# Vision transformer block with class token and mixture-of-experts feed-forward layer

A Trainium2 kernel in raw Bass, and a series of changes to it. Each change is traced through the code, then its result is given.

The kernel runs one transformer block over groups of 512 patch tokens, with the QKV, gate and feed-forward weights resident in SBUF as split float32r pairs. Each engine has its own instruction stream and loops over the groups, with the last group written out after the loop; PE multiplies into eight PSUM banks, the Scalar and Vector engines evacuate and split results, Pool computes powers and low parts, and the sync queue moves data. The class token is computed once, mostly in gaps of the last group: six feed-forward rows of 384 columns pass through `bank[1]`, `bank[5]`, `bank[6]` and `bank[7]` into `c_ffn`, which reuses the memory of `xg`. Per-group `Signal` semaphores order the token work, and the counters `c_pe`, `c_act`, `c_dve` and `c_pool` order the class work.

## The inputs

The reference program's inputs, by name, type and shape:

~~~text
x: float32 [32, 3, 128, 128]
cls_tok: float32 [1, 1, 192]
L0_tok_W_proj: float32 [192, 768]
L0_tok_b_proj: float32 [192]
L0_attn_W_Q: float32 [12, 192, 64]
L0_attn_b_Q: float32 [12, 64]
L0_attn_W_K: float32 [12, 192, 64]
L0_attn_b_K: float32 [12, 64]
L0_attn_W_V: float32 [12, 192, 64]
L0_attn_b_V: float32 [12, 64]
L0_attn_W_O: float32 [12, 64, 192]
L0_attn_b_O: float32 [192]
L0_ffn_gate_weight: float32 [8, 192]
L0_ffn_gate_bias: float32 [8]
L0_ffn_w1: float32 [8, 128, 192]
L0_ffn_w2: float32 [8, 192, 128]
L0_ffn_w3: float32 [8, 128, 192]
L0_ffn_sw1: float32 [128, 192]
L0_ffn_sw2: float32 [192, 128]
L0_ffn_sw3: float32 [128, 192]
~~~

## The kernel

This version passes the check below. Parts that the changes do not touch are left out, as marked.

~~~python
from contextlib import ExitStack
import concourse.bass as bass
from concourse import mybir
F32 = mybir.dt.float32
F32R = mybir.dt.float32r
ALU = mybir.AluOpType
ACT = mybir.ActivationFunctionType
AX_X = mybir.AxisListType.X
P = 128
HUGE = 3.0e38
IGNORE = -100000.0
LN_EPS = 1e-05
SUM_EPS = 1e-06
class Signal:
    def __init__(self, sem, per_group, before=0):
        self.sem, self.per_group, self.before = sem, per_group, before
    def at(self, g, n):
        return g * self.per_group + (self.before + n)
def vit_tower(nc, xt, w_proj, w_qkv, w_o, w_gate, w_ffn, w_2, b_heads, b_tokens, cls_rows, out):
    NG, _, KC, TG = xt.shape
    D = w_proj.shape[2]
    DR = D - P
    HP = w_o.shape[1]
    DH = 64
    HD = HP * P
    NE = w_2.shape[1]
    NR = NE - 1
    NQ = DH
    NK = NQ + 1
    IMG = TG // NQ
    NT = TG // P
    SC = 2 * NK
    NH2 = HP // 2
    VR = 64
    CB = HP
    NGRP = 4
    assert D == P + DR and DR == 64 and TG == 512 and NQ == 64
    with ExitStack() as ctx:
        def sb(name, shape, dt=F32):
            return ctx.enter_context(nc.sbuf_tensor(name, shape, dt))
        def over(base, first, name, shape, dt=F32):
            return nc.alloc_sbuf_tensor_at(name, shape, dt, offset=base + 4 * first)
        def sem(name):
            return ctx.enter_context(nc.semaphore(name))
        bank = [ctx.enter_context(nc.psum_tensor(f"bank{i}", [P, 512], F32)) for i in range(8)]
# ... lines 46 to 55 left out
        NW = w_qkv.shape[2]
        qkv_a = sb("qkv_a", [P, 2, NW], F32R)
        qkv_d = sb("qkv_d", [P, 2, NW], F32R)
        NF = w_ffn.shape[2]
        ffn_a = sb("ffn_a", [P, 2, NF], F32R)
        ffn_d = sb("ffn_d", [P, 2, NF], F32R)
        gate_a = sb("gate_a", [P, 2, NR], F32R)
        gate_d = sb("gate_d", [P, 2, NR], F32R)
# ... lines 64 to 123 left out
        c_kv = pn[0:1].rearrange("p b n c -> p (b n c)")
        c_ffn = xg[0:1].rearrange("p c t -> p (c t)")[:, 0:NF]
        c_raw = c_ffn.rearrange("p (e a n) -> p e a n", a=2, n=P)
        c_hid = sb("c_hid", [P, 2, NE], F32R)
        c_cw = sb("c_cw", [1, NR])
        c_out = sb("c_out", [1, D])
        WT = NW // 3
# ... lines 131 to 144 left out
        f_hi, f_lo = sem("f_hi"), sem("f_lo")
        c_pe, c_act, c_dve, c_pool = sem("c_pe"), sem("c_act"), sem("c_dve"), sem("c_pool")
        tok_done = Signal(sem("tok_done"), NT)
        h0_done = Signal(sem("h0_done"), NT)
# ... lines 149 to 154 left out
        NQKV = 2 * HP + 2 * NT
# ... lines 156 to 179 left out
        NGS = 23
# ... lines 181 to 197 left out
        A_, D_ = slice(0, P), slice(P, D)
        RW = 384
        EARLY = 4
        def expert(c):
            return NR if c == 0 else c - 1
        def spread_after(c):
            return {EARLY: (1, 2, 3), EARLY + 1: (4, 5)}.get(c, (c,) if c > EARLY else ())
        def weighed_after(c):
            return {EARLY: (1, 2), EARLY + 1: (3, 4), EARLY + 2: (5, 6)}.get(c, (c,) if c > EARLY else ())
        def spread_bank(c):
            return bank[(0, 1, 3)[c % 3]]
        def split_products(a_hi, a_lo, d, w_a, w_d, cols):
            return [(a_hi, w_a[:, 0, cols]), (a_hi, w_a[:, 1, cols]), (a_lo, w_a[:, 0, cols]),
                    (d, w_d[:, 0, cols]), (d, w_d[:, 1, cols])]
        def qkv_third(i):
            n = (i + 1) % 3
            return slice(n * WT, (n + 1) * WT)
        def wait_apart(eng, semaphore, value):
            eng.wait_ge(semaphore, value)
            eng.sem_inc(waited, 1)
        def y_bank(t):
            return bank[(2, 3, 0, 1)[t]]
# ... lines 220 to 226 left out
        def projected(t):
            return bank[(0, 2, 3, 4)[t]]
        def embedded(t, first=False):
            return bank[4 + t] if first else bank[(1, 5, 6, 7)[t]]
        def class_place(n):
            return ((bank[1], None), (bank[5], None), (bank[1], 0), (bank[6], None), (bank[7], None),
                    (bank[5], 1))[n]
        block = ctx.enter_context(nc.Block())
        @block.sync
        def _(sp):
            def third(i, w, c):
                sp.dma_start(stage[:, i, :, :], w[:, :, c]).then_inc(d_raw[i], 16)
            def first(i):
                c = slice(2 * i, 2 * i + 2)
                sp.dma_start(wproj[:, c, :], w_proj[:, c, :]).then_inc(d_first[i], 16)
                sp.dma_start(xg[:, c, :], xt[0][:, c, :]).then_inc(d_first[i], 16)
            sp.dma_start(crows[:], cls_rows).then_inc(d_cls, 16)
            first(0)
            third(0, w_qkv, qkv_third(0))
            third(1, w_qkv, qkv_third(1))
            first(1)
            third(2, w_qkv, qkv_third(2))
            first(2)
            sp.dma_start(btok[:], b_tokens.to_broadcast([P, D + NR])).then_inc(d_small, 16)
            sp.dma_start(bheads[:], b_heads).then_inc(d_small, 16)
            sp.dma_start(wo_raw[:, :, 1, :], w_o).then_inc(d_wo, 16)
            for i in range(3):
                sp.wait_ge(w_hi, 2 * (i + 1))
                sp.wait_ge(w_lo, 2 * (i + 1))
                third(i, w_ffn, slice(i * WT, (i + 1) * WT))
            sp.dma_start(gate_raw[:], w_gate).then_inc(d_gate, 16)
            sp.dma_start(w2_raw[:, :, 1, :], w_2).then_inc(d_w2, 16)
            sp.wait_ge(tok_done.sem, tok_done.at(0, NT))
            sp.dma_start(xg[:], xt[1]).then_inc(x_loaded, 16)
            def store_group(g, t0=0, t1=NT):
                sp.wait_ge(y_kept.sem, y_kept.at(g, 2 * t1))
                for i in range(2):
                    dst = out[bass.ds(g * IMG + 2 * t0, 2 * (t1 - t0)), 1:1 + NQ, :].rearrange(
                        "(t i) q n -> i q t n", i=2)[i]
                    sp.dma_start(dst, h1[i * NQ:(i + 1) * NQ, t0:t1, :]).then_inc(stored, 16)
            with sp.Fori(0, NG - 2) as g:
                sp.wait_ge(tok_done.sem, tok_done.at(g + 1, NT))
                sp.dma_start(xg[:], xt[bass.ds(g + 2, 1)].rearrange("a p c t -> (a p) c t")
                             ).then_inc(x_loaded, 16)
                store_group(g)
            store_group(NG - 2)
            sp.wait_ge(c_dve, 18)
            sp.dma_start(out[:, 0, :].rearrange("(a b) n -> a b n", a=1),
                         c_out[:].unsqueeze(1).to_broadcast([1, NG * IMG, D])).then_inc(stored, 16)
            store_group(NG - 1, 0, 2)
            store_group(NG - 1, 2, 4)
            sp.wait_ge(stored, 32 + NG * 32 + 32 + 16)
        @block.gpsimd
        def _(pool):
            steps = [0]
            def step(ins):
                ins.then_inc(pool_step, 1)
                steps[0] += 1
                pool.wait_ge(pool_step, steps[0])
# ... lines 286 to 305 left out
            def rstd(var, done):
                nc.gpsimd.tensor_tensor(var, var, power[0:var.shape[0], 0:var.shape[1]], ALU.pow
                                        ).then_inc(done, 1)
# ... lines 309 to 330 left out
            def hidden_low(g, c):
                pool.wait_ge(f_up.sem, f_up.at(g, c + 1))
                e = expert(c)
                nc.gpsimd.tensor_tensor(hid_lo[:, e, :], hid[:, e, :], hid_hi[:, e, :].bitcast(F32),
                                        ALU.subtract).then_inc(f_low.sem, 1)
# ... lines 336 to 349 left out
            def rstd2_of(g):
                pool.wait_ge(ln2.sem, ln2.at(g, 7))
                rstd(mv2[:, 0:3, 1], rstd2.sem)
                pool.wait_ge(ln2.sem, ln2.at(g, 10))
                rstd(mv2[:, 3:NT, 1], rstd2.sem)
# ... lines 355 to 365 left out
            rstd2_of(NG - 1)
            pool.wait_ge(c_act, 14)
            nc.gpsimd.tensor_tensor(c_raw[:, :, 0, :], c_raw[:, :, 0, :], c_raw[:, :, 1, :], ALU.mult
                                    ).then_inc(c_pool, 1)
# ... lines 370 to 377 left out
        def _(pe):
# ... lines 379 to 394 left out
            def turn(g, normal, turned, to_a, to_d):
                for t in range(NT):
                    pe.wait_ge(normal.sem, normal.at(g, t + 1))
                    a = pe.transpose(to_a[:, t * P:(t + 1) * P], xn[:, t, 0:P], ident[:])
                    if t == NT - 1:
                        a.then_inc(turned.sem, 1)
                    d = pe.transpose(to_d[0:DR, t * P:(t + 1) * P], xn[:, t, P:D], ident[:])
                d.then_inc(turned.sem, 1)
            def wait_tokens(g, part, hi, lo):
                if part == 0:
                    pe.wait_ge(hi.sem, hi.at(g, 1))
                else:
                    pe.wait_ge(lo.sem, lo.at(g, part))
            def qkv(g, chunks):
                for n in chunks:
# ... lines 410 to 414 left out
                    if n < 2 * HP:
                        parts = split_products(xa_hi[:], xa_lo[:], xd[:], qkv_a, qkv_d,
                                               slice(n * P, (n + 1) * P))
                        for i, (x, w) in enumerate(parts):
                            if n == 0 and i in (0, 2, 3):
                                wait_tokens(g, (0, None, 1, 2)[i], x1_hi, x1_lo)
                            mm = pe.matmul(dst[:], w, x, start=(i == 0), stop=(i == 4))
# ... lines 422 to 430 left out
            def scores(g, t):
# ... lines 432 to 435 left out
                for j in range(HP):
                    if t >= 1 and j % NH2 == 0:
                        wait_apart(pe, s_masked.sem, s_masked.at(g, 2 * (t - 1) + j // NH2 + 1))
                    for i in range(2):
# ... lines 440 to 446 left out
            def turn_p(g, t):
                pe.wait_ge(p_done.sem, p_done.at(g, t + 1))
                for half in range(2):
                    if t >= 1:
                        pe.wait_ge(p_kept.sem, p_kept.at(g, 2 * (t - 1) + half + 1))
                    if t >= 1 and half == 0:
                        pe.wait_ge(pc_low.sem, pc_low.at(g, t))
                    for j in range(NH2):
                        jj = half * NH2 + j
                        mm = pe.transpose(bank[4 + half][:, j * P:(j + 1) * P],
                                          pn[:, t % 2, 2 * jj:2 * jj + 2, :].rearrange("p i k -> p (i k)"),
                                          ident[:])
                    if half == 0:
                        for h in range(2):
                            hs = slice(h * NQ, (h + 1) * NQ)
                            for i in range(2):
                                c0 = NH2 * P + i * NQ
                                mm = pe.matmul(bank[4][h * 32:(h + 1) * 32, c0:c0 + NQ],
                                               pcls[hs, t % 2, i, :], ident[hs, hs], start=True, stop=True)
                    mm.then_inc(p_turned.sem, 1)
            def values(g, t):
                wait_apart(pe, qkv_kept.sem, qkv_kept.at(g, 2 * HP + 2 * t + 2))
                if t >= 1:
                    wait_apart(pe, z_low.sem, z_low.at(g, 2 * t))
                for j in range(HP):
                    if j % NH2 == 0:
                        wait_apart(pe, p_kept.sem, p_kept.at(g, 2 * t + j // NH2 + 1))
                    for h in range(2):
                        for i in range(2):
                            ks = slice(i * NQ, (i + 1) * NQ)
                            mm = pe.matmul(bank[6 + i][h * DH:(h + 1) * DH, j * NQ:(j + 1) * NQ],
                                           v[ks, t, (2 * j + h) * DH:(2 * j + h + 1) * DH],
                                           pt[ks, t % 2, j, h * NQ:(h + 1) * NQ], start=True, stop=True)
                            if j == HP - 1 and h == 1:
                                mm.then_inc(z_done.sem, 1)
            def project(g, t):
                if t == 0:
                    pe.wait_ge(o_split, 4)
                pe.wait_ge(z_low.sem, z_low.at(g, 2 * t + 2))
                for j in range(HP):
                    pe.matmul(projected(t)[:, 0:2 * D], z_hi[:, j, t, :], wo[:, j].rearrange("p a n -> p (a n)"),
                              start=(j == 0), stop=False)
                    pe.matmul(projected(t)[:, 0:D], z_lo[:, j, t, :], wo[:, j, 0, :], start=False, stop=False)
                pe.wait_ge(pc_low.sem, pc_low.at(g, t + 1))
                pe.matmul(projected(t)[:, 0:2 * D], pct[:, t, :], vw[:].rearrange("p a n -> p (a n)"),
                          start=False, stop=True).then_inc(wo_done.sem, 1)
            def gate(g):
                for t in range(NT):
                    tok = slice(t * P, (t + 1) * P)
                    dst = bank[2][:, t * 2 * NR:(t + 1) * 2 * NR]
                    for i, (x, w) in enumerate(((xa_hi, gate_a), (xa_lo, gate_a), (xd, gate_d))):
                        if t == 0:
                            wait_tokens(g, i, x2_hi, x2_lo)
                        mm = pe.matmul(dst, x[:, tok], w[:].rearrange("p a e -> p (a e)"),
                                       start=(i == 0), stop=(i == 2))
                mm.then_inc(gate_done.sem, 1)
            def hidden(g, c):
                e = expert(c)
                if c == 0 and not last(g):
                    pe.wait_ge(h0_done.sem, h0_done.at(g + 1, NT))
                for n, done in ((0, f1_done), (1, f3_done)):
                    if c >= 2 and n == 0:
                        pe.wait_ge(silu_done.sem, silu_done.at(g, c - 1))
                    if c >= 2 and n == 1:
                        pe.wait_ge(f_prod.sem, f_prod.at(g, c - 1))
                    c0 = (2 * e + n) * P
                    parts = split_products(xa_hi[:], xa_lo[:], xd[:], ffn_a, ffn_d, slice(c0, c0 + P))
                    for i, (x, w) in enumerate(parts):
                        mm = pe.matmul(bank[4 + 2 * n + c % 2][:], w, x, start=(i == 0), stop=(i == 4))
                    mm.then_inc(done.sem, 1)
            def spread_weight(g, c):
                if c == 1:
                    pe.wait_ge(cw_hi.sem, cw_hi.at(g, 1))
                    pe.wait_ge(cw_lo.sem, cw_lo.at(g, 1))
                if c >= 4:
                    pe.wait_ge(f_hid.sem, f_hid.at(g, c - 3))
                pe.matmul(spread_bank(c)[:], onehot[:, expert(c), :], cwt[:], start=True, stop=True
                          ).then_inc(w_spread.sem, 1)
            def experts(g):
                for c in range(NE):
                    hidden(g, c)
                    if c == EARLY - 1:
                        pe.wait_ge(gate_step.sem, gate_base(g, NGS))
                        for t in range(NT):
                            mm = pe.matmul(bank[3][0:40, t * P:(t + 1) * P], cw[:, t, :], ident[:],
                                           start=True, stop=True)
                        mm.then_inc(cw_turned.sem, 1)
                    for n in spread_after(c):
                        spread_weight(g, n)
                    if c == 6 and last(g):
                        class_hidden()
                    if c == 7 and last(g):
                        class_output()
            def down(g):
                for t in range(NT):
                    for n in range(NE):
                        e = expert(n)
                        if t == 0:
                            pe.wait_ge(f_up.sem, f_up.at(g, n + 1))
                            if n < NE - 1:
                                pe.wait_ge(f_low.sem, f_low.at(g, n + 1))
                            else:
                                pe.wait_ge(f_last.sem, f_last.at(g, 1))
                        tok = slice(t * P, (t + 1) * P)
                        pe.matmul(y_bank(t)[:, 0:2 * D], hid_hi[:, e, tok],
                                  w2[:, e].rearrange("p a n -> p (a n)"), start=(n == 0), stop=False)
                        mm = pe.matmul(y_bank(t)[:, 0:D], hid_lo[:, e, tok], w2[:, e, 0, :],
                                       start=False, stop=(n == NE - 1))
                    mm.then_inc(y_done.sem, 1)
            def last(g):
                return isinstance(g, int) and g == NG - 1
            def gate_base(g, n):
                return gate_step.at(g, n) + (NGS if last(g) else 0)
            def class_columns(n):
                pe.matmul(bank[n][:, 0:2], c_xn[:, 0:P], ones[0:1, :], start=True, stop=True)
                pe.matmul(bank[n][:, 2:4], c_xn[:, P:2 * P], ones[0:1, :], start=True, stop=True
                          ).then_inc(c_pe, 1)
            def class_row(dst, w_a, w_d, c0):
                parts = split_products(c_a_hi[:, 0:1], c_a_lo[:, 0:1], c_d[:, 0:1], w_a, w_d,
                                       slice(c0, c0 + RW))
                for i, (x, w) in enumerate(parts):
                    mm = pe.matmul(dst[0:1, 0:RW], x, w, start=(i == 0), stop=(i == 4))
                return mm
            def turn_rows(dst, row, count):
                for n in range(count):
                    mm = pe.matmul(dst[:, 2 * n:2 * n + 2], row(n), ones[0:1, :], start=True, stop=True)
                mm.then_inc(c_pe, 1)
            def class_gate():
                for i, (x, w) in enumerate(((c_a_hi, gate_a), (c_a_lo, gate_a), (c_d, gate_d))):
                    mm = pe.matmul(bank[0][0:1, 256:256 + 2 * NR], x[:, 0:1],
                                   w[:].rearrange("p a e -> p (a e)"), start=(i == 0), stop=(i == 2))
                mm.then_inc(c_pe, 1)
            def class_ffn(n):
                dst, before = class_place(n)
                if before is not None:
                    pe.wait_ge(c_act, 8 + before)
                class_row(dst, ffn_a, ffn_d, n * RW).then_inc(c_pe, 1)
            def class_hidden():
                pe.wait_ge(c_pool, 4)
                turn_rows(bank[2], lambda e: c_raw[:, e, 0, :], NE)
# ... lines 587 to 596 left out
            class_columns(0)
            pe.wait_ge(c_act, 2)
            pe.wait_ge(c_dve, 5)
            embed_first(0)
            for n in range(2):
                for i in range(2):
                    pe.wait_ge(w_hi, 2 * n + 2)
                    pe.wait_ge(w_lo, 2 * n + 2)
                    mm = class_row(bank[2 * n + i], qkv_a, qkv_d, HD + (2 * n + i) * RW)
                if n == 1:
                    mm.then_inc(c_pe, 1)
                embed_first(n + 1)
            pe.wait_ge(c_act, 3)
            turn_rows(bank[0], lambda n: c_kv[:, n * P:(n + 1) * P], 2 * HP)
            turn(0, xn1, x1_turned, bank[2], bank[4])
# ... lines 612 to 619 left out
            def attention(g):
                if last(g):
                    pe.wait_ge(x1_lo.sem, x1_lo.at(g, 2))
                    for n in range(2):
                        mm = pe.matmul(bank[5][0:1, 0:D], ones[0:VR, 0:1], vw[0:VR, n, :].bitcast(F32),
                                       start=(n == 0), stop=(n == 1))
                    mm.then_inc(c_pe, 1)
                    qkv(g, range(3))
                    pe.wait_ge(y_kept.sem, y_kept.at(g, 0))
                    pe.wait_ge(c_dve, 12)
                    class_columns(1)
                    qkv(g, range(3, 6))
                    pe.wait_ge(c_act, 6)
                    pe.wait_ge(c_dve, 13)
                    class_gate()
                    qkv(g, range(6, 2 * HP))
                    pe.wait_ge(gate_step.sem, gate_step.at(g, 1))
                else:
                    qkv(g, range(2 * HP))
                v0 = 2 * HP
                qkv(g, range(v0, v0 + 1))
                scores(g, 0)
                qkv(g, range(v0 + 1, v0 + 2))
                scores(g, 1)
                qkv(g, range(v0 + 2, v0 + 4))
                scores(g, 2)
                qkv(g, range(v0 + 4, v0 + 5))
                turn_p(g, 0)
                qkv(g, range(v0 + 5, v0 + 6))
                values(g, 0)
                turn_p(g, 1)
                qkv(g, range(v0 + 6, v0 + 7))
                scores(g, 3)
                project(g, 0)
                values(g, 1)
                qkv(g, range(v0 + 7, v0 + 8))
                turn_p(g, 2)
                project(g, 1)
                values(g, 2)
                turn_p(g, 3)
                pe.wait_ge(qkv_kept.sem, qkv_kept.at(g, NQKV))
                embed_or_class(g, 0)
                project(g, 2)
                values(g, 3)
                embed_or_class(g, 1)
                project(g, 3)
            def embed_or_class(g, n):
                if last(g):
                    class_ffn(n)
                    if n == 1:
                        class_ffn(2)
                else:
                    embed(g + 1, [n])
            with pe.Fori(0, NG - 1) as g:
                attention(g)
                embed(g + 1, [2])
                turn(g, xn2, x2_turned, bank[0], bank[3])
                embed(g + 1, [3])
                pe.wait_ge(f_lo, 8)
                gate(g)
                experts(g)
                pe.wait_ge(silu_done.sem, silu_done.at(g, NE))
                turn(g + 1, xn1, x1_turned, bank[4], bank[5])
                down(g)
            g = NG - 1
            attention(g)
            for n in range(3, NF // RW):
                class_ffn(n)
            turn(g, xn2, x2_turned, bank[0], bank[3])
            gate(g)
            experts(g)
            pe.wait_ge(c_dve, 18)
            down(g)
        @block.scalar
        def _(act):
            def split_hi(g, turned, hi, from_a, from_d):
                act.wait_ge(turned.sem, turned.at(g, 1))
                nc.scalar.copy(xa_hi[:], from_a[:]).then_inc(hi.sem, 1)
                act.wait_ge(turned.sem, turned.at(g, 2))
                nc.scalar.copy(xd[0:DR, :], from_d[0:DR, :]).then_inc(hi.sem, 1)
            def keep_qkv(g, chunks):
                for n in chunks:
                    act.wait_ge(qkv_done.sem, qkv_done.at(g, n + 1))
                    src = qkv_place(n)[0]
                    if n < HP:
                        ins = nc.scalar.activation(q[:, n].rearrange("p t c -> p (t c)"), src[:], ACT.Identity,
                                                   bias=bq[:, n:n + 1])
                    elif n < 2 * HP:
                        ins = nc.scalar.activation(k[:, n - HP, :, 0:NQ],
                                                   src[:].rearrange("p (m c) -> p m c", c=NQ), ACT.Identity,
                                                   bias=bk[:, n - HP:n - HP + 1])
                    else:
                        if n == 2 * HP:
                            act.wait_ge(f_lo, 8)
                        t, half = divmod(n - 2 * HP, 2)
                        ins = nc.scalar.copy(v[:, t, half * (HD // 2):(half + 1) * (HD // 2)],
                                             src[:, 0:HD // 2])
                    ins.then_inc(qkv_kept.sem, 1)
            def exp(g, t):
                act.wait_ge(s_shifted.sem, s_shifted.at(g, t + 1))
                nc.scalar.activation(s[:, t % 2, :], s[:, t % 2, :], ACT.Exp).then_inc(s_exp.sem, 1)
            def keep_p(g, t):
                for half in range(2):
                    act.wait_ge(p_turned.sem, p_turned.at(g, 2 * t + half + 1))
                    if half == 0:
                        nc.scalar.copy(pct[0:VR, t, :], bank[4][0:VR, NH2 * P:(NH2 + 1) * P])
                    nc.scalar.copy(pt[:, t % 2, half * NH2:(half + 1) * NH2, :].rearrange("p j c -> p (j c)"),
                                   bank[4 + half][:, 0:NH2 * P]).then_inc(p_kept.sem, 1)
            def keep_z(g, t):
                for i in range(2):
                    act.wait_ge(z_done.sem, z_done.at(g, 2 * t + i + 1))
                    nc.scalar.copy(z_hi[:, :, t, i * NQ:(i + 1) * NQ],
                                   bank[6 + i][:, 0:HP * NQ].rearrange("p (j c) -> p j c", c=NQ)
                                   ).then_inc(z_kept.sem, 1)
            def attention(g):
                v0 = 2 * HP
                if last(g):
                    keep_qkv(g, range(3))
                    class_hi(1, 6)
                    keep_qkv(g, range(3, 9))
                    act.wait_ge(gate_step.sem, gate_step.at(g, 2))
                    nc.scalar.activation(g_sc[0:1, 0, :], g_sc[0:1, 0, :], ACT.Exp, scale=-1.0
                                         ).then_inc(c_act, 1)
                    keep_qkv(g, range(9, v0 + 2))
                else:
                    keep_qkv(g, range(v0 + 2))
                exp(g, 0)
                keep_qkv(g, range(v0 + 2, v0 + 4))
                exp(g, 1)
                keep_qkv(g, range(v0 + 4, v0 + 5))
                keep_p(g, 0)
                keep_qkv(g, range(v0 + 5, v0 + 6))
                exp(g, 2)
                keep_z(g, 0)
                keep_p(g, 1)
                keep_qkv(g, range(v0 + 6, v0 + 7))
                exp(g, 3)
                keep_z(g, 1)
                keep_qkv(g, range(v0 + 7, v0 + 8))
                keep_p(g, 2)
                keep_z(g, 2)
                keep_p(g, 3)
                if last(g):
                    keep_class_row(0)
                keep_z(g, 3)
            def keep_class_row(n):
                act.wait_ge(c_pe, 8 + n)
                nc.scalar.copy(c_ffn[:, n * RW:(n + 1) * RW], class_place(n)[0][0:1, 0:RW]).then_inc(c_act, 1)
            def experts(g):
                act.wait_ge(gate_step.sem, gate_base(g, 2))
                nc.scalar.activation(g_sc[:], g_sc[:], ACT.Exp, scale=-1.0).then_inc(g_exp.sem, 1)
                if last(g):
                    nc.scalar.activation(c_raw[:, :, 0, :], c_raw[:, :, 0, :], ACT.Silu).then_inc(c_act, 1)
                for c in range(NE):
                    act.wait_ge(f1_done.sem, f1_done.at(g, c + 1))
                    if c >= 2:
                        act.wait_ge(f_prod.sem, f_prod.at(g, c - 1))
                    nc.scalar.activation(silu[:, c % 2, :], bank[4 + c % 2][:], ACT.Silu
                                         ).then_inc(silu_done.sem, 1)
                    for n in (0,) if c == 2 else weighed_after(c - 1):
                        hidden_up(g, n)
                    if c == EARLY - 1:
                        act.wait_ge(cw_turned.sem, cw_turned.at(g, 1))
                        nc.scalar.copy(cwt[:], bank[3][0:40, :]).then_inc(cw_hi.sem, 1)
                for n in weighed_after(NE - 1):
                    hidden_up(g, n)
            def hidden_up(g, c):
                if c == 0:
                    act.wait_ge(f_prod.sem, f_prod.at(g, 1))
                else:
                    act.wait_ge(f_hid.sem, f_hid.at(g, c))
                nc.scalar.copy(hid_hi[:, expert(c), :], hid[:, expert(c), :]
                               ).then_inc(f_up.sem, 1)
            def last(g):
                return isinstance(g, int) and g == NG - 1
            def gate_base(g, n):
                return gate_step.at(g, n) + (NGS if last(g) else 0)
            def class_hi(b, c_pe_step):
                act.wait_ge(c_pe, c_pe_step)
                nc.scalar.copy(c_a_hi[:], bank[b][:, 0:2]).then_inc(c_act, 1)
                nc.scalar.copy(c_d[:], bank[b][:, 2:4]).then_inc(c_act, 1)
            def expert_weights_hi(i):
                act.wait_ge(d_raw[i], 32)
                c = slice(i * WT, (i + 1) * WT)
                for n, w in enumerate((ffn_a, ffn_d)):
                    nc.scalar.copy(w[:, 0, c], stage[:, i, n, :]).then_inc(f_hi, 1)
            class_hi(0, 1)
            for i in range(3):
                act.wait_ge(d_raw[i], 16)
                for n, w in enumerate((qkv_a, qkv_d)):
                    nc.scalar.copy(w[:, 0, qkv_third(i)], stage[:, i, n, :]).then_inc(w_hi, 1)
            act.wait_ge(c_pe, 2)
            for n in range(4):
                ins = nc.scalar.copy(c_kv[:, n * RW:(n + 1) * RW], bank[n][0:1, 0:RW])
            ins.then_inc(c_act, 1)
            expert_weights_hi(0)
            expert_weights_hi(1)
            split_hi(0, x1_turned, x1_hi, bank[2], bank[4])
            act.wait_ge(c_pe, 4)
            nc.scalar.copy(vw[0:VR, 0, :], bank[3][0:VR, 0:D])
            nc.scalar.copy(vw[VR:P, 0, :], bank[3][0:VR, 0:D]).then_inc(c_act, 1)
            expert_weights_hi(2)
            act.wait_ge(d_small, 32)
            with act.Fori(0, NG - 1) as g:
                attention(g)
                split_hi(g, x2_turned, x2_hi, bank[0], bank[3])
                experts(g)
                split_hi(g + 1, x1_turned, x1_hi, bank[4], bank[5])
            g = NG - 1
            attention(g)
            for n in range(1, NF // RW):
                keep_class_row(n)
            split_hi(g, x2_turned, x2_hi, bank[0], bank[3])
            experts(g)
        @block.vector
        def _(dve):
            def split_lo(g, hi, lo, from_a, from_d):
                dve.wait_ge(hi.sem, hi.at(g, 1))
                nc.vector.tensor_tensor(xa_lo[:], from_a[:], xa_hi[:].bitcast(F32), ALU.subtract
                                        ).then_inc(lo.sem, 1)
                dve.wait_ge(hi.sem, hi.at(g, 2))
                nc.vector.tensor_tensor(xd[DR:P, :], from_d[0:DR, :], xd[0:DR, :].bitcast(F32),
                                        ALU.subtract).then_inc(lo.sem, 1)
            def keep_h0(g, tiles, first=False):
                for t in tiles:
                    dve.wait_ge(tok_done.sem, tok_done.at(g, t + 1))
                    nc.vector.tensor_tensor(h0[:, t, :], embedded(t, first)[:, 0:D], bproj, ALU.add
                                            ).then_inc(h0_done.sem, 1)
            def h0_stats(g, tiles):
                for t in tiles:
                    dve.wait_ge(h0_done.sem, h0_done.at(g, t + 1))
                    nc.vector.bn_stats(stats1[:, t, :], h0[:, t, :]).then_inc(ln1.sem, 1)
            def keep_h1(g, t):
                dve.wait_ge(wo_done.sem, wo_done.at(g, t + 1))
                if t == 0:
                    dve.wait_ge(y_stored.sem, y_stored.at(g, 0))
                nc.vector.tensor_tensor(h1[:, t, :], projected(t)[:, 0:D], h0[:, t, :], ALU.add
                                        ).then_inc(h1_done.sem, 1)
                dve.wait_ge(h1_done.sem, h1_done.at(g, 2 * t + 1))
                nc.vector.tensor_tensor(h1[:, t, :], projected(t)[:, D:2 * D], h1[:, t, :], ALU.add
                                        ).then_inc(h1_done.sem, 1)
                dve.wait_ge(h1_done.sem, h1_done.at(g, 2 * t + 2))
                nc.vector.bn_stats(stats2[:, t, :], h1[:, t, :]).then_inc(ln2.sem, 1)
            def low_z(g, t):
                for i in range(2):
                    dve.wait_ge(z_kept.sem, z_kept.at(g, 2 * t + i + 1))
                    img = slice(i * NQ, (i + 1) * NQ)
                    nc.vector.tensor_tensor(z_lo[:, :, t, img],
                                            bank[6 + i][:, 0:HP * NQ].rearrange("p (j c) -> p j c", c=NQ),
                                            z_hi[:, :, t, img].bitcast(F32), ALU.subtract
                                            ).then_inc(z_low.sem, 1)
            def low_pc(g, t):
                dve.wait_ge(p_kept.sem, p_kept.at(g, 2 * t + 1))
                nc.vector.tensor_tensor(pct[VR:P, t, :], bank[4][0:VR, NH2 * P:(NH2 + 1) * P],
                                        pct[0:VR, t, :].bitcast(F32), ALU.subtract).then_inc(pc_low.sem, 1)
            def aggregate(g, tiles, stats, mv, ln, before=0):
                n = before + len(tiles)
                wait_apart(dve, ln.sem, ln.at(g, n))
                for t in tiles:
                    nc.vector.bn_aggr(mv[:, t, :], stats[:, t, :]).then_inc(ln.sem, 1)
                dve.wait_ge(ln.sem, ln.at(g, n + len(tiles)))
                var = mv[:, tiles[0]:tiles[-1] + 1, 1]
                nc.vector.tensor_scalar(var, var, LN_EPS, None, ALU.add).then_inc(ln.sem, 1)
            def normalise(g, tiles, h, mv, rstd, normal, after=1):
                dve.wait_ge(rstd.sem, rstd.at(g, after))
                for t in tiles:
# ... lines 886 to 973 left out
            def weights(np, nt, ss, tot):
                for c in (0, 32):
                    ins = nc.vector.tensor_tensor(cw[0:np, 0:nt, c:c + NR], ss,
                                                  tot.unsqueeze(2).to_broadcast([np, nt, NR]), ALU.mult)
                return ins
            def last(g):
                return isinstance(g, int) and g == NG - 1
            def gate_base(g, n):
                return gate_step.at(g, n) + (NGS if last(g) else 0)
            def gating(g):
                dve.wait_ge(gate_done.sem, gate_done.at(g, 1))
                between = {2: lambda: None if last(g) else h0_stats(g + 1, [0, 1]), 11: lambda: product(g, 0), 15: lambda: product(g, 1)}
                n, ss, tot = route(
                    P, NT, bank[2][:, 0:2 * NR * NT].rearrange("p (t c) -> p t c", t=NT),
# ... lines 988 to 991 left out
            def keep_weights(g):
                dve.wait_ge(cw_turned.sem, cw_turned.at(g, 1))
                dve.wait_ge(cw_hi.sem, cw_hi.at(g, 1))
                nc.vector.tensor_tensor(cwt[32:40, :], bank[3][32:40, :], cwt[32:40, :].bitcast(F32),
                                        ALU.subtract).then_inc(cw_lo.sem, 1)
# ... lines 997 to 1006 left out
            def experts(g):
                for c in range(2, NE):
                    if c == 8 and last(g):
                        dve.wait_ge(c_pe, 15)
                        nc.vector.tensor_tensor(c_out[:], bank[2][0:1, 0:D], c_h1[:], ALU.add
                                                ).then_inc(c_dve, 1)
                        dve.wait_ge(c_dve, 17)
                        nc.vector.tensor_tensor(c_out[:], bank[2][0:1, D:2 * D], c_out[:], ALU.add
                                                ).then_inc(c_dve, 1)
                    product(g, c)
                    if c == EARLY - 1:
                        keep_weights(g)
                    if c == 2 and not last(g):
                        h0_stats(g + 1, [2, 3])
                    for n in weighed_after(c):
                        weigh(g, n)
                    if c == 6 and last(g):
                        dve.wait_ge(c_pe, 14)
                        cols = bank[2][:, 0:2 * NE].rearrange("p (e n) -> p e n", n=2)[:, :, 0]
                        nc.vector.tensor_copy(c_hid[:, 0, :], cols).then_inc(c_dve, 1)
                        dve.wait_ge(c_dve, 15)
                        nc.vector.tensor_tensor(c_hid[:, 1, :], cols, c_hid[:, 0, :].bitcast(F32),
                                                ALU.subtract).then_inc(c_dve, 1)
                    if not last(g):
                        if c == 3:
                            aggregate(g + 1, range(NT), stats1, mv1, ln1)
                        if c in (4, 5):
                            normalise(g + 1, [c - 4], h0, mv1, rstd1, xn1)
                        if c == 7:
                            normalise(g + 1, [2, 3], h0, mv1, rstd1, xn1)
# ... lines 1037 to 1053 left out
            def class_lo(b, act_step):
                dve.wait_ge(c_act, act_step)
                nc.vector.tensor_tensor(c_a_lo[:], bank[b][:, 0:2], c_a_hi[:].bitcast(F32), ALU.subtract)
                nc.vector.tensor_tensor(c_d[DR:P, :], bank[b][DR:P, 2:4], c_d[DR:P, :].bitcast(F32),
                                        ALU.subtract).then_inc(c_dve, 1)
# ... lines 1059 to 1085 left out
            split_lo(0, x1_hi, x1_lo, bank[2], bank[4])
            dve.wait_ge(c_act, 4)
            for h in range(2):
                nc.vector.tensor_tensor(vw[h * VR:(h + 1) * VR, 1, :], bank[3][0:VR, 0:D],
# ... lines 1090 to 1100 left out
            def attention(g):
                mask(g, 0)
                shift(g, 0)
                mask(g, 1)
                sums(g, 0)
                shift(g, 1)
                mask(g, 2)
                sums(g, 1)
                shift(g, 2)
                low_pc(g, 0)
                low_z(g, 0)
                sums(g, 2)
                low_pc(g, 1)
                mask(g, 3)
                shift(g, 3)
                sums(g, 3)
                low_z(g, 1)
                low_pc(g, 2)
                keep_h1(g, 0)
                low_z(g, 2)
                low_pc(g, 3)
                keep_h1(g, 1)
                keep_h1(g, 2)
                aggregate(g, range(3), stats2, mv2, ln2)
                low_z(g, 3)
                normalise(g, range(3), h1, mv2, rstd2, xn2)
                keep_h1(g, 3)
                aggregate(g, range(3, NT), stats2, mv2, ln2, before=7)
                normalise(g, range(3, NT), h1, mv2, rstd2, xn2, after=2)
# ... lines 1130 to 1146 left out
            n, ss, tot = route(1, 1, bank[0][0:1, 256:256 + 2 * NR].rearrange("p (t c) -> p t c", t=1),
                               lambda: dve.wait_ge(c_act, 7), lambda n: gate_step.at(g, n))
            dve.wait_ge(gate_step.sem, gate_step.at(g, n))
            weights(1, 1, ss, tot).then_inc(gate_step.sem, 1)
# ... lines 1151 to 1158 left out
def kernel(x, cls_tok, L0_tok_W_proj, L0_tok_b_proj, L0_attn_W_Q, L0_attn_b_Q, L0_attn_W_K, L0_attn_b_K,
# ... lines 1160 to 1165 left out
    B, C, H, W = x.shape
    p, groups = 16, 4
    D = L0_tok_W_proj.shape[0]
# ... lines 1169 to 1172 left out
    def chunks(w):
        return np.asarray(w).reshape(-1, 128, w.shape[-1]).transpose(1, 0, 2)
    def blocks(w):
        return np.stack([w[0:128], np.concatenate([w[128:], w[128:]])], 1)
    def heads_last(w):
        return np.asarray(w).transpose(1, 0, 2).reshape(D, nh * dh)
    def by_pair(b):
        return np.asarray(b).reshape(nh // 2, 2 * dh).T
# ... lines 1181 to 1198 left out
    args = [nc.dram_tensor(name, a.shape, F32, kind="ExternalInput").ap() for name, a in arrays.items()]
    out = nc.dram_tensor("out", (B, n + 1, D), F32, kind="ExternalOutput").ap()
# ... lines 1201 to 1204 left out
~~~

## The check

Each version is built for the chip and then run in the instruction-level simulator with its race detector on. The run must end, and the outputs must be finite and agree with the reference within bounds. A version can fail by a data race (a PSUM bank conflict among them), a semaphore race, a deadlock, NaN or inf, wrong values, a read of memory that it has not written, or a refusal by the build. The simulator fills memory that was never written with NaN and refuses most reads of bytes that still belong to an earlier tile.

## Change 1, to the kernel above

~~~diff
--- before.py
+++ after.py
@@ -504,6 +504,8 @@
                 e = expert(c)
                 if c == 0 and not last(g):
                     pe.wait_ge(h0_done.sem, h0_done.at(g + 1, NT))
+                if c == 1 and last(g):
+                    pe.wait_ge(c_act, 13)
                 for n, done in ((0, f1_done), (1, f3_done)):
                     if c >= 2 and n == 0:
                         pe.wait_ge(silu_done.sem, silu_done.at(g, c - 1))
@@ -683,9 +685,11 @@
                 down(g)
             g = NG - 1
             attention(g)
-            for n in range(3, NF // RW):
+            for n in range(3, 4):
                 class_ffn(n)
             turn(g, xn2, x2_turned, bank[0], bank[3])
+            for n in range(4, NF // RW):
+                class_ffn(n)
             gate(g)
             experts(g)
             pe.wait_ge(c_dve, 18)
@@ -736,11 +740,11 @@
                 if last(g):
                     keep_qkv(g, range(3))
                     class_hi(1, 6)
-                    keep_qkv(g, range(3, 9))
+                    keep_qkv(g, range(3, 7))
                     act.wait_ge(gate_step.sem, gate_step.at(g, 2))
                     nc.scalar.activation(g_sc[0:1, 0, :], g_sc[0:1, 0, :], ACT.Exp, scale=-1.0
                                          ).then_inc(c_act, 1)
-                    keep_qkv(g, range(9, v0 + 2))
+                    keep_qkv(g, range(7, v0 + 2))
                 else:
                     keep_qkv(g, range(v0 + 2))
                 exp(g, 0)
@@ -827,9 +831,11 @@
                 split_hi(g + 1, x1_turned, x1_hi, bank[4], bank[5])
             g = NG - 1
             attention(g)
-            for n in range(1, NF // RW):
+            for n in range(1, 4):
                 keep_class_row(n)
             split_hi(g, x2_turned, x2_hi, bank[0], bank[3])
+            for n in range(4, NF // RW):
+                keep_class_row(n)
             experts(g)
         @block.vector
         def _(dve):
~~~

In the last group, the change moves `class_ffn` and `keep_class_row` for rows 4 and 5 behind the `xn2` turn and `split_hi`, adds a PE wait on `c_act` 13, and runs the class gate's `Exp` two chunks earlier. Two things are to be checked: whether `Silu` reads `c_raw` only after rows 4 and 5 have landed, and whether `hidden` overwrites `bank[5]` and `bank[7]` only after their rows are copied.

`Silu` reads `c_raw[:, :, 0, :]`, the first 128 of every 256 columns of `c_ffn`. `keep_class_row(4)` writes columns 1536 to 1919 and row 5 writes 1920 to 2303, so both fill columns that `Silu` reads. On the Scalar queue both now follow `split_hi`. After them, the wait ahead of `Silu` is `act.wait_ge(gate_step.sem, gate_base(g, 2))`. Its chain runs back through `gate_done` to `gate`, which waits on `x2_hi` and `x2_lo`, and so carries completions only up to `split_hi`. Between two compute instructions of the Scalar engine, queue order does not replace a semaphore: the Trainium skill's page "VectorE: DVE Perf Modes" reports a ScalarE accumulator output read stale by the next instruction. `Silu` is unordered after row 4's write, and after row 5's.

For `hidden`, `keep_class_row(n)` makes `c_act` 8 + n, so 13 is row 5. PE waits for it before expert 1 touches `bank[5]` and `bank[7]`, and expert 0 uses banks 4 and 6. That place holds, but the wait stands behind `gate` on PE and gives the Scalar engine nothing before `Silu`. The read of `xg` through `c_raw` races with row 4's copy.

Verdict: it fails with a data race.

Result: the version failed with a data race.

~~~text
RaceCondition: Single-core race (core 0)
READ(xg) without proper synchronization with prior op WRITE(xg) which is Activation instruction #280, but this READ is only synchronized with Activation instructions through #279.
Prior Instruction I-2472 : ACT TensorCopy wait:S[c_pe]>=12 out=[dt.float32@xg_set+1536:[[3072, 1], [1, 384]]] in=[dt.float32@bank7_set:[[512, 1], [1, 384]]]  update:S[c_act]++1
Current Instruction I-2477 : ACT Activation out=[dt.float32@xg_set:[[3072, 1], [256, 9], [1, 128]]] in=[dt.float32@xg_set:[[3072, 1], [256, 9], [1, 128]], 0, 1, 0] func=ActivationFunctionType.Silu  update:S[c_act]++1
~~~

## Change 2, to the kernel above

~~~diff
--- before.py
+++ after.py
@@ -504,6 +504,8 @@
                 e = expert(c)
                 if c == 0 and not last(g):
                     pe.wait_ge(h0_done.sem, h0_done.at(g + 1, NT))
+                if c == 1 and last(g):
+                    pe.wait_ge(c_act, 13)
                 for n, done in ((0, f1_done), (1, f3_done)):
                     if c >= 2 and n == 0:
                         pe.wait_ge(silu_done.sem, silu_done.at(g, c - 1))
@@ -683,9 +685,11 @@
                 down(g)
             g = NG - 1
             attention(g)
-            for n in range(3, NF // RW):
+            for n in range(3, 4):
                 class_ffn(n)
             turn(g, xn2, x2_turned, bank[0], bank[3])
+            for n in range(4, NF // RW):
+                class_ffn(n)
             gate(g)
             experts(g)
             pe.wait_ge(c_dve, 18)
@@ -736,11 +740,11 @@
                 if last(g):
                     keep_qkv(g, range(3))
                     class_hi(1, 6)
-                    keep_qkv(g, range(3, 9))
+                    keep_qkv(g, range(3, 7))
                     act.wait_ge(gate_step.sem, gate_step.at(g, 2))
                     nc.scalar.activation(g_sc[0:1, 0, :], g_sc[0:1, 0, :], ACT.Exp, scale=-1.0
                                          ).then_inc(c_act, 1)
-                    keep_qkv(g, range(9, v0 + 2))
+                    keep_qkv(g, range(7, v0 + 2))
                 else:
                     keep_qkv(g, range(v0 + 2))
                 exp(g, 0)
@@ -769,6 +773,7 @@
                 act.wait_ge(gate_step.sem, gate_base(g, 2))
                 nc.scalar.activation(g_sc[:], g_sc[:], ACT.Exp, scale=-1.0).then_inc(g_exp.sem, 1)
                 if last(g):
+                    act.wait_ge(c_act, 13)
                     nc.scalar.activation(c_raw[:, :, 0, :], c_raw[:, :, 0, :], ACT.Silu).then_inc(c_act, 1)
                 for c in range(NE):
                     act.wait_ge(f1_done.sem, f1_done.at(g, c + 1))
@@ -827,9 +832,11 @@
                 split_hi(g + 1, x1_turned, x1_hi, bank[4], bank[5])
             g = NG - 1
             attention(g)
-            for n in range(1, NF // RW):
+            for n in range(1, 4):
                 keep_class_row(n)
             split_hi(g, x2_turned, x2_hi, bank[0], bank[3])
+            for n in range(4, NF // RW):
+                keep_class_row(n)
             experts(g)
         @block.vector
         def _(dve):
~~~

In the last group, the change moves class rows 4 and 5 behind the `xn2` turn and `split_hi`, runs the class gate's `Exp` earlier, and adds `c_act` 13 waits before `hidden`'s second expert and before `Silu`. Two things are to be checked: whether `c_act` reaches 13 without depending on anything behind either wait, and whether `gate_step` reaches its second step without chunks the Scalar engine has yet to keep.

`c_act` is 6 after `class_hi(1, 6)`, 7 after the class `Exp`, and 8 + n after `keep_class_row(n)`, so 13 is row 5. That copy needs `c_pe` 13 from `class_ffn(5)`, and the `split_hi` ahead of it needs the two `x2_turned` increments of `turn`. PE issues `turn`, rows 4 and 5 and `gate` before `hidden(g, 1)` with its wait. `class_ffn(5)` asks for `c_act` 9, which is row 1, copied before `split_hi`. On the Scalar queue rows 4 and 5 stand ahead of the wait before `Silu`. Thus 13 arrives without passing either wait, and then banks 5 and 7 have been read and `c_ffn` is complete.

PE issues `class_gate` after `qkv(g, range(3, 6))` and before `qkv(g, range(6, 2 * HP))`, behind `c_act` 6 and `c_dve` 13. `route` is given the row of `bank[0]` that it wrote, and the lambda passed with it waits for `c_act` 7, the `Exp` itself. Step 2 therefore rests on chunks 0 to 5. The Scalar engine keeps 0 to 6 before this wait and 7 to `v0 + 1` after it, each once, so nothing is held in a circle.

Verdict: it passes the check.

Result: the version passed the check.

## Change 3, to the kernel above

~~~diff
--- before.py
+++ after.py
@@ -827,9 +827,11 @@
                 split_hi(g + 1, x1_turned, x1_hi, bank[4], bank[5])
             g = NG - 1
             attention(g)
-            for n in range(1, NF // RW):
+            for n in range(1, 5):
                 keep_class_row(n)
             split_hi(g, x2_turned, x2_hi, bank[0], bank[3])
+            for n in range(5, NF // RW):
+                keep_class_row(n)
             experts(g)
         @block.vector
         def _(dve):
~~~

The change moves only the Scalar engine's copy of class row 5 behind the last group's `split_hi`, with the PE order and all waits left alone. Two things are to be checked: whether the `Silu` on `c_raw` is ordered after the copy of row 5 into `c_ffn`, and whether `hidden` for the second expert writes `bank[5]` only after `keep_class_row(5)` has read it.

Row 5 fills `c_ffn` columns 1920 to 2303. `Silu` reads the first 128 of every 256 columns, among them 2048 to 2175. The copy of row 5 now stands behind `split_hi` on the Scalar queue, and the wait ahead of `Silu` is for `gate_step`. That count follows `gate_done`, and the latest Scalar work `gate` waited for is `split_hi`'s two copies, directly and through `x2_lo`. No semaphore carries row 5's completion to `Silu`.

`class_place(5)` is `bank[5]`, and `hidden(g, 1)` writes `bank[4 + 2 * n + c % 2]`, which is `bank[5]` for `n == 0`. In the last group `hidden` has waits only from `c >= 2`, so PE goes from `gate` through expert 0, in banks 4 and 6, to expert 1 knowing nothing newer than `split_hi`. Row 4 in `bank[7]` is safe, being copied ahead of `split_hi`; row 5 is not. PE can write all partitions of `bank[5]` during the Scalar read of partition 0. This fault is met before the one at `Silu`, because PE needs no further signal after `gate`, while `Silu` needs two Vector steps behind `gate_done`.

Verdict: it fails with a data race.

Result: the version failed with a data race.

~~~text
PsumBankConflict: PSUM bank conflict (core 0): PE WRITE(bank5) and the earlier Activation READ(bank5) both use PSUM bank 5, partitions 0-31, and nothing orders them: the earlier instruction is Activation instruction #281 and engine PE is only synchronized with Activation instructions through #280. Two engines may not access one 2048-byte PSUM bank within the same 32-partition quadrant at the same time, reads included and whether or not their bytes overlap (here partitions 0-0 on Activation and 0-127 on PE): the bank is one single-ported RAM per partition and the hardware does not arbitrate. On trn2 the NEFF runs to completion and NRT reports TRAINIUM_NC_ERROR_TYPE_PSUM_COLLISION (NRT_EXEC_COMPLETED_WITH_ERR, code 1004), a colliding read can return corrupted data and a colliding Activation or DVE write is mostly dropped; measured for every pairing of a PE write, an Activation read or write and a DVE read or write in one block, clean across quadrants and across banks. Order the two with a semaphore wait, or put them on different banks. (neuron-cc's scheduler fences such pairs, in a pass concourse does not run; Tile serializes the accesses to each PSUM bank.)
[cut]
~~~

## Change 4, on top of change 2

~~~diff
--- before.py
+++ after.py
@@ -685,10 +685,10 @@
                 down(g)
             g = NG - 1
             attention(g)
-            for n in range(3, 4):
+            for n in range(3, 5):
                 class_ffn(n)
             turn(g, xn2, x2_turned, bank[0], bank[3])
-            for n in range(4, NF // RW):
+            for n in range(5, NF // RW):
                 class_ffn(n)
             gate(g)
             experts(g)
@@ -832,10 +832,10 @@
                 split_hi(g + 1, x1_turned, x1_hi, bank[4], bank[5])
             g = NG - 1
             attention(g)
-            for n in range(1, 4):
+            for n in range(1, 5):
                 keep_class_row(n)
             split_hi(g, x2_turned, x2_hi, bank[0], bank[3])
-            for n in range(4, NF // RW):
+            for n in range(5, NF // RW):
                 keep_class_row(n)
             experts(g)
         @block.vector
~~~

The change moves class row 4 back in front of the `xn2` turn on PE and in front of `split_hi` on the Scalar engine, leaving only row 5 behind them. Two things are to be checked: whether the `c_act` 13 waits still cover row 5 for both `hidden` and `Silu`, and whether `bank[7]` is free of `values` results when `class_ffn(4)` writes it.

The rows are still copied in the order 0 to 5, each adding one to `c_act` from 7, so row 4 makes it 12 and row 5 makes it 13. On the Scalar queue only row 4's place has moved. PE waits for 13 in `hidden` before the loop over `n`, ahead of the writes to `bank[5]` and `bank[7]`. The Scalar engine waits for 13 directly before `Silu`. Row 5 itself needs `c_pe` 13, and `class_ffn(5)` stands after `turn` and before `gate`, so PE gives it ahead of its own wait. Both waits cover row 5 and can be met.

`values(g, 3)` fills `bank[6]` and `bank[7]`. `keep_z(g, 3)` reads them, and `low_z(g, 3)` reads them again after `z_kept`, bringing `z_low` to 8 for the group. `project(g, 3)` waits for `z_low.at(g, 2 * t + 2)`, which is that 8, and it ends `attention(g)` on PE. `class_ffn(4)` is issued after it, so both readers have finished with `bank[7]`.

Verdict: it passes the check.

Result: the version passed the check.

## Change 5, to the kernel above

~~~diff
--- before.py
+++ after.py
@@ -683,9 +683,11 @@
                 down(g)
             g = NG - 1
             attention(g)
-            for n in range(3, NF // RW):
+            for n in range(3, 5):
                 class_ffn(n)
             turn(g, xn2, x2_turned, bank[0], bank[3])
+            for n in range(5, NF // RW):
+                class_ffn(n)
             gate(g)
             experts(g)
             pe.wait_ge(c_dve, 18)
~~~

The change has PE issue `class_ffn(5)` after the last group's `xn2` turn, while the Scalar engine still copies all class rows before `split_hi`. Two things are to be checked: whether PE can reach `class_ffn(5)` without any signal the Scalar engine gives only after `keep_class_row(5)`, and whether `hidden` writes `bank[5]` only after that row has been copied.

`turn` waits only for `xn2`, which the Vector engine's `normalise` gives after `keep_h1`. Behind `keep_h1` stand `project` and, through it, `low_z` and `keep_z(g, 3)`; the last of these is queued on the Scalar engine ahead of rows 1 to 5. `class_ffn(5)` then waits for `c_act` 8 + 1 = 9. Row 1 gives that count after `class_ffn(1)`, which PE issued inside `attention(g)`. The Scalar engine may stop at row 5 for `c_pe` 13, but PE needs neither `x2_hi` nor a later `c_act` to get there, so no circle forms.

After `class_ffn(5)`, PE enters `gate`, which waits for `x2_hi.at(g, 1)`. That increment belongs to a `split_hi` copy queued behind `keep_class_row(5)`. The Trainium skill's page "PSUM — Partial Sum Buffer" states that ScalarE's queue is strict FIFO and that an update attached to an engine instruction fires on completion, so row 5 has been read by then. `hidden(g, 1)` writes `bank[5]` only after `gate`. The same increment stands behind `gate_done` and `gate_step`, so `Silu` follows every copy into `c_ffn`.

Verdict: it passes the check.

Result: the version passed the check.

## Change 6, on top of change 4

~~~diff
--- before.py
+++ after.py
@@ -685,11 +685,9 @@
                 down(g)
             g = NG - 1
             attention(g)
-            for n in range(3, 5):
+            for n in range(3, NF // RW):
                 class_ffn(n)
             turn(g, xn2, x2_turned, bank[0], bank[3])
-            for n in range(5, NF // RW):
-                class_ffn(n)
             gate(g)
             experts(g)
             pe.wait_ge(c_dve, 18)
~~~

The change has PE issue `class_ffn(5)` with the earlier class rows before the `xn2` turn, while the Scalar engine still copies row 5 after `split_hi`. Two things are to be checked: whether the row in `bank[5]` stays intact until `keep_class_row(5)` has read it, and whether the `c_act` 9 wait in `class_ffn(5)` can be met before the turn is issued.

After `class_ffn(5)` fills `bank[5]`, PE's next writes are `turn` into `bank[0]` and `bank[3]`, `gate` into `bank[2]`, and expert 0 of `hidden` into `bank[4]` and `bank[6]`. Expert 1 is the first to return to `bank[5]`, and before it stands `pe.wait_ge(c_act, 13)`. `keep_class_row(n)` makes `c_act` 8 + n, so 13 is given by the copy of row 5 itself. That copy needs `c_pe` 13, already issued, and the `split_hi` before it needs `x2_turned`, which PE gives ahead of the wait. The row stays intact until it is read. `Silu` waits for the same 13.

The wait in `class_ffn(5)` is for `8 + before`, which is 9, the copy of row 1. The Scalar engine makes that copy before `split_hi`, once `c_pe` is 9, and `class_ffn(1)` was issued in `embed_or_class(g, 1)`. Ahead of it on that queue are row 0 and `keep_z(g, 3)`, fed by `class_ffn(0)` and `values(g, 3)`, also issued inside `attention(g)`. Nothing in this chain comes from `turn`, so PE passes the wait and goes on to it.

Verdict: it passes the check.

Result: the version passed the check.

## Change 7, on top of change 2

~~~diff
--- before.py
+++ after.py
@@ -685,11 +685,9 @@
                 down(g)
             g = NG - 1
             attention(g)
-            for n in range(3, 4):
+            for n in range(3, NF // RW):
                 class_ffn(n)
             turn(g, xn2, x2_turned, bank[0], bank[3])
-            for n in range(4, NF // RW):
-                class_ffn(n)
             gate(g)
             experts(g)
             pe.wait_ge(c_dve, 18)
~~~

The change has PE issue class rows 3 to 5 together before the `xn2` turn, while the Scalar engine still copies rows 4 and 5 after `split_hi`. Two things are to be checked: whether `bank[7]` and `bank[5]` keep those rows until `keep_class_row` has read them, and whether `class_ffn(5)` can pass its `c_act` wait without needing the turn that follows it.

`class_ffn(4)` fills `bank[7]` and `class_ffn(5)` fills `bank[5]`. Until expert 1, PE then writes `bank[0]` and `bank[3]` in `turn`, `bank[2]` in `gate`, and `bank[4]` and `bank[6]` for expert 0. Row 3 in `bank[6]` was copied ahead of `split_hi`, whose `x2_hi` increments `gate` requires. Expert 1 writes banks 5 and 7 behind `pe.wait_ge(c_act, 13)`. The count is 7 after the class `Exp`, and rows 0 to 5 raise it to 13, so both remaining copies are finished by then. They need `c_pe` 12 and 13 and the `x2_turned` pair, all given before that wait. `Silu` has its own wait for 13.

`class_ffn(5)` waits for `c_act` 9. Row 0 gives 8 inside the Scalar engine's `attention(g)`, and row 1 gives 9 as the first copy after it, before `split_hi`. Row 1 asks for `c_pe` 9, and PE issued `class_ffn(1)` ahead of `project(g, 3)`. The `x2_turned` wait lies further along the Scalar queue, past rows 2 and 3. The count of 9 therefore arrives while `turn` is still unissued, and PE continues.

Verdict: it passes the check.

Result: the version passed the check.

## Change 8, on top of change 7

~~~diff
--- before.py
+++ after.py
@@ -771,7 +771,6 @@
                 act.wait_ge(gate_step.sem, gate_base(g, 2))
                 nc.scalar.activation(g_sc[:], g_sc[:], ACT.Exp, scale=-1.0).then_inc(g_exp.sem, 1)
                 if last(g):
-                    act.wait_ge(c_act, 13)
                     nc.scalar.activation(c_raw[:, :, 0, :], c_raw[:, :, 0, :], ACT.Silu).then_inc(c_act, 1)
                 for c in range(NE):
                     act.wait_ge(f1_done.sem, f1_done.at(g, c + 1))
@@ -830,11 +829,9 @@
                 split_hi(g + 1, x1_turned, x1_hi, bank[4], bank[5])
             g = NG - 1
             attention(g)
-            for n in range(1, 4):
+            for n in range(1, NF // RW):
                 keep_class_row(n)
             split_hi(g, x2_turned, x2_hi, bank[0], bank[3])
-            for n in range(4, NF // RW):
-                keep_class_row(n)
             experts(g)
         @block.vector
         def _(dve):
~~~

The change moves the Scalar engine's copies of class rows 4 and 5 back before `split_hi` and removes its `c_act` 13 wait before the class `Silu`. Two things are to be checked: whether the chain from `x2_hi` through `gate_done` to `gate_step` orders all `c_ffn` copies before `Silu`, and whether every copy can finish without the `xn2` turn, which PE issues after all class rows.

The Scalar queue now holds rows 1 to 5, then `split_hi`, then `experts`. `gate` waits for `x2_hi` 1 and, through `x2_lo` 2, for `x2_hi` 2. Those increments belong to copies behind row 5 on a strict FIFO queue, and they fire on completion, so they stand behind every copy into `c_ffn`. The last `gate` matmul gives `gate_done`, `gating` waits for it, and its steps raise `gate_step`. The Scalar engine waits for `gate_base(g, 2)` before the `Exp` that precedes `Silu`. That wait, crossing PE and the Vector engine, orders all six rows before the read of `c_raw`.

Rows 1 to 5 wait for `c_pe` 9 to 13. PE issues `class_ffn(1)` and `class_ffn(2)` in `attention(g)` and the other three directly after it, ahead of `turn`. The inner waits are `c_act` 8 for row 2 and 9 for row 5, given by the copies of rows 0 and 1, whose own matmuls come earlier. All copies can finish with `turn` unissued. `c_act` is then 13, so the PE wait before expert 1 is met as well.

Verdict: it passes the check.

Result: the version passed the check.

## Change 9, on top of change 4

~~~diff
--- before.py
+++ after.py
@@ -773,7 +773,6 @@
                 act.wait_ge(gate_step.sem, gate_base(g, 2))
                 nc.scalar.activation(g_sc[:], g_sc[:], ACT.Exp, scale=-1.0).then_inc(g_exp.sem, 1)
                 if last(g):
-                    act.wait_ge(c_act, 13)
                     nc.scalar.activation(c_raw[:, :, 0, :], c_raw[:, :, 0, :], ACT.Silu).then_inc(c_act, 1)
                 for c in range(NE):
                     act.wait_ge(f1_done.sem, f1_done.at(g, c + 1))
~~~

The change removes the Scalar engine's `c_act` 13 wait before the class `Silu`, with class row 5 still copied after `split_hi`. Two things are to be checked: whether some remaining wait makes the copy of row 5 into `c_ffn` complete before `Silu` reads `c_raw`, and whether the PE wait on `c_act` 13 still keeps `hidden` from writing `bank[5]` before `keep_class_row(5)` has read it.

`keep_class_row(5)` writes `c_ffn` columns 1920 to 2303, and `Silu` reads 2048 to 2175 of them through `c_raw[:, :, 0, :]`. On the Scalar queue the copy stands after `split_hi`, followed by the `gate_step` wait, the `Exp` on `g_sc` and `Silu`. `gate_step` follows `gate_done`, and `gate` waited for `x2_hi` and `x2_lo`, which reach back to `split_hi`'s copies and to rows 1 to 4 ahead of them. Row 5 is the one copy queued after those increments. PE does wait for `c_act` 13, but in `hidden` for expert 1, after it has issued the matmul that gives `gate_done`, so that knowledge does not travel with `gate_step`. Only queue order and elapsed time separate row 5's write from `Silu`'s read of `xg`; no semaphore does.

`bank[5]` is written by `hidden(g, 1)` behind `pe.wait_ge(c_act, 13)`. Row 5 gives 8 + 5 = 13 when its copy ends, so the bank has been read by then. That place holds; the unordered read of row 5 in `c_raw` remains.

Verdict: it fails with a data race.

Result: the version failed with a data race.

~~~text
RaceCondition: Single-core race (core 0)
READ(xg) without proper synchronization with prior op WRITE(xg) which is Activation instruction #281, but this READ is only synchronized with Activation instructions through #280.
Prior Instruction I-2474 : ACT TensorCopy wait:S[c_pe]>=13 out=[dt.float32@xg_set+1920:[[3072, 1], [1, 384]]] in=[dt.float32@bank5_set:[[512, 1], [1, 384]]]  update:S[c_act]++1
Current Instruction I-2477 : ACT Activation out=[dt.float32@xg_set:[[3072, 1], [256, 9], [1, 128]]] in=[dt.float32@xg_set:[[3072, 1], [256, 9], [1, 128]], 0, 1, 0] func=ActivationFunctionType.Silu  update:S[c_act]++1
~~~
